# A change to a kernel

A Trainium2 kernel in raw Bass. Each change is traced through the code before it is run; then its result is given, and at the end why.

## The inputs

From the reference program:

~~~python
kernel_name = 'mk_audio_tower_d1_tok_audfeat1024_r4_e1e198'
~~~

The reference program's inputs, by name, type and shape:

~~~text
x: float32 [32, 80, 750]
L0_tok_W: float32 [640, 256]
L0_tok_b: float32 [256]
L0_tok_gamma: float32 [256]
L0_tok_beta: float32 [256]
L0_attn_w_qkv: float32 [768, 256]
L0_attn_w_proj: float32 [256, 256]
L0_attn_b_proj: float32 [256]
L0_ffn_W_router: float32 [8, 256]
L0_ffn_b_router: float32 [8]
L0_ffn_experts_inter: float32 [8, 256, 1024]
L0_ffn_experts_out: float32 [8, 1024, 256]
~~~

## The kernel

This version passes the check below. Parts that the changes do not touch are left out, as marked.

~~~python
from contextlib import ExitStack
import concourse.bass as bass
from concourse import mybir
ALU = mybir.AluOpType
ACT = mybir.ActivationFunctionType
AX = mybir.AxisListType
F32 = mybir.dt.float32
F32R = mybir.dt.float32r
BF16 = mybir.dt.bfloat16
I32 = mybir.dt.int32
U32 = mybir.dt.uint32
P = 128
# ... lines 13 to 15 left out
def words(ap):
    return ap.bitcast(F32)
def need(eng, sem, value):
    if isinstance(value, int) and value <= 0:
        return
    eng.wait_ge(sem, value)
# ... lines 22 to 26 left out
def audio_tower(nc, x, tok_w, tok_b, gamma, beta, wqk_t, wv_t, wp_t, b_proj, wr_t, b_router, w_in, w_out,
                out, tokens_dram, table_dram):
    B, MELS, FRAMES = x.shape
    D = tok_w.shape[2]
    TAPS = tok_w.shape[1]
    HOP = TAPS // 2
    N = (FRAMES - TAPS) // HOP + 1
    PAIRS = B // 2
    NP = 2 * N
    T = 124
    TILES = NP // T
    TOKENS = B * N
    CT = D // P
    HEADS, HS = 16, D // 16
    HT = P // HS
# ... lines 42 to 51 left out
    SCALE = HS ** -0.5
# ... lines 53 to 59 left out
    assert TILES * T == NP and SLOTS >= CAP and HALF <= 512 and CAP * E * 4 >= TOKENS * 5
# ... lines 61 to 65 left out
    with ExitStack() as ctx:
        sems = {}
        def sem(name):
            sems[name] = ctx.enter_context(nc.semaphore(name))
            return sems[name]
        big = ctx.enter_context(nc.sbuf_tensor("big", [P, HT * 2 * CT * NP], F32R))
        RING = 4
        probs_all = ctx.enter_context(nc.sbuf_tensor("probs_all", [P, RING, 4 * N], F32))
# ... lines 74 to 80 left out
        assert CT * INNER == ITILES * D and CT * INNER <= RING * 4 * N and 3 * CT * INNER <= HT * 2 * CT * NP
# ... lines 82 to 84 left out
        with ExitStack() as mem:
            def sb(name, shape, dt=F32):
                return mem.enter_context(nc.sbuf_tensor(name, shape, dt))
            def bank(name):
                return mem.enter_context(nc.psum_tensor(name, [P, 512], F32))
            score = mem.enter_context(nc.psum_tensor("score", [P, 4, 512], F32))
            heads_out = [bank(f"heads_out{i}") for i in range(2)]
            work = [bank(f"work{i}") for i in range(2)]
            ASIDE = NP + 12
            ident = sb("ident", [P, P])
            pick = sb("pick", [P, 4, P])
            before_f = sb("before_f", [P, T])
            before = sb("before", [P, T], BF16)
            ones_b = sb("ones_b", [P, T], BF16)
            expert_id = sb("expert_id", [P, E])
# ... lines 100 to 114 stand in the diff
            bet = sb("bet", [P, D])
            xa = sb("xa", [P, XCOLS], F32R)
            xb = sb("xb", [P, XCOLS], F32R)
            h0 = sb("h0", [P, TILES, D])
            h0_next = sb("h0_next", [P, TILES, D])
            h0_kept = sb("h0_kept", [P, TILES, D])
            xn = sb("xn", [P, TILES, D])
            stats = sb("stats", [P, TILES, 6])
            mv = sb("mv", [P, TILES, 2])
            ve = sb("ve", [P, TILES])
            lnv = sb("lnv", [P, TILES])
            ra = sb("ra", [P, TILES])
# ... lines 127 to 129 left out
            KPAD = N + K0 + P
            xth = sb("xth", [P, CT, KPAD], F32R)
            xtl = sb("xtl", [P, CT, KPAD], F32R)
            q_hl = sb("q_hl", [P, 2, CT, NP], F32R)
            q_diag = big[:].rearrange("p (h s c q) -> p h s c q", h=HT, s=2, c=CT)
            kh = sb("kh", [P, CT, KPAD], F32R)
            kl = sb("kl", [P, CT, KPAD], F32R)
            v = [sb(f"v{i}", [P, 2, 2, HEADS, 2 * HS]) for i in range(2)]
            probs = [probs_all[:, i, :] for i in range(RING)]
            stage = probs_all[:].rearrange("p r q -> p (r q)")[:, 0:TAPS * D]
            flat = big[:]
            mel_wl = flat[:, 0:TAPS * D].rearrange("p (f d) -> p f d", f=TAPS)
# ... lines 142 to 156 stand in the diff
            mv2 = sb("mv2", [P, TILES, 2])
            ve2 = sb("ve2", [P, TILES])
            lnv2 = sb("lnv2", [P, TILES])
            ra2 = sb("ra2", [P, TILES])
            rb2 = sb("rb2", [P, TILES])
            rc2 = sb("rc2", [P, TILES])
            rstd2 = sb("rstd2", [P, TILES])
            x2t = sb("x2t", [P, CT, NP])
            lg = sb("lg", [P, TILES, E])
            top = sb("top", [P, TILES, 8])
            top_at = sb("top_at", [P, TILES, 8], U32)
            topd = sb("topd", [P, TILES, 8])
# ... lines 169 to 185 left out
            patch_w_loaded = sem("patch_w_loaded")
            w_loaded = sem("w_loaded")
            w_stage_free = sem("w_stage_free")
            dve_setup = sem("dve_setup")
            pool_setup = sem("pool_setup")
            mel_moved = sem("mel_moved")
            setup_moved = sem("setup_moved")
# ... lines 193 to 210 left out
            q_spread = [sem(f"q_spread{c}") for c in range(CT)]
            scores_done = sem("scores_done")
            exp_done = sem("exp_done")
            clamp_done = sem("clamp_done")
            ln_done = sem("ln_done")
            max_done = sem("max_done")
            square_done = sem("square_done")
            causal_done = sem("causal_done")
            pv_done = sem("pv_done")
            u_made = sem("u_made")
            den_moved = sem("den_moved")
            inv_made = sem("inv_made")
# ... lines 223 to 230 stand in the diff
            ln2_var = sem("ln2_var")
            ln2_guess = sem("ln2_guess")
            xn2_made = sem("xn2_made")
            h1_stored = sem("h1_stored")
            tokens_stored = sem("tokens_stored")
            x2t_done = sem("x2t_done")
            x2t_made = sem("x2t_made")
            logits_done = sem("logits_done")
            top_ready = sem("top_ready")
            top_exp = sem("top_exp")
            hot_made = sem("hot_made")
            rank_done = sem("rank_done")
# ... lines 243 to 254 left out
            rest_split = sem("rest_split")
# ... lines 256 to 282 left out
                return t[:rows, at:at + HOP * (T - 1) + 1:HOP]
            def frames(n):
                if isinstance(n, int):
                    src = x[2 * n], x[2 * n + 1]
                else:
                    src = [x[bass.ds(2 * n + b, 1)].rearrange("b m t -> (b m) t") for b in range(2)]
                return [(xraw[:MELS, 0:BATCH_COLS], src[0][:, 0:BATCH_COLS]),
                        (xraw[:MELS, BATCH_COLS:MID], src[1][:, 0:BATCH_COLS + HOP]),
                        (xraw[:MELS, MID:MID + MID_HALF], src[0][:, HOP * (T + 1):HOP * (T + 1) + MID_HALF]),
                        (xraw[:MELS, MID + MID_HALF:XCOLS], src[1][:, HOP:HOP + MID_HALF])]
            block = mem.enter_context(nc.Block())
# ... lines 294 to 301 stand in the diff
                sp.dma_start(words(xa[STACK:STACK + 1, :]), words(one_line)).then_inc(mel_moved, 16)
                sp.dma_start(words(xb[STACK:STACK + 1, :]), words(one_line)).then_inc(mel_moved, 16)
                sp.dma_start(wr[:], wr_t.rearrange("(c p) e -> p c e", p=P)).then_inc(w_loaded, 16)
# ... lines 305 to 325 stand in the diff
                def stack(n):
                    h = STACK - MELS
                    sp.wait_ge(xh_made, n)
                    sp.dma_start(words(xa[MELS:STACK, :]), words(xa[0:h, :])).then_inc(x_stacked, 16)
                    sp.dma_start(words(xb[MELS:STACK, :]), words(xa[h:MELS, :])).then_inc(x_stacked, 16)
                def load_x(n2, parts):
                    sp.wait_ge(xl_made, n2)
                    for cols, src in parts:
                        sp.dma_start(cols, src).then_inc(x_loaded, 16)
                def count(value):
                    return value if isinstance(value, int) else sp.snap(value)
                def spread_q(n, ct):
                    wait_apart(sp, qk_lo, n * 4 + 2 * ct + 1, sp_passed)
                    need(sp, scores_done, n * UNITS + 6 * ct - 6)
                    for h in range(HT):
                        sp.dma_start(words(q_diag[HS * h:HS * h + HS, h, :, ct]),
                                     words(q_hl[HS * h:HS * h + HS, :, ct])).then_inc(q_spread[ct], 16)
                def move_den(n):
                    wait_apart(sp, u_made, n * 4 + 4, sp_passed)
                    need(sp, inv_made, n)
                    for g in range(4):
                        h = 4 * g * DEN_CUT
                        sp.dma_start(den[h:h + 4 * DEN_CUT, :], u[HS:P:2 * HS, g, :]).then_inc(den_moved, 16)
                def move_rden(n):
                    wait_apart(sp, inv_made, n + 1, sp_passed)
                    need(sp, spread_done, 4 * n)
                    sp.dma_start(rden[0:HEADS, :], den_inv[:]).then_inc(rden_moved, 16)
                def keep_h0(i):
                    if here(i):
                        if not isinstance(i, int) or i:
                            wait_apart(sp, h1_made, i, sp_passed)
                        sp.wait_ge(h0_next_moved, i * 16 + 16)
                        sp.dma_start(h0_kept[:T], h0_next[:T]).then_inc(h0_kept_moved, 16)
                    if here(i + 1):
                        if here(i):
                            wait_apart(sp, h0_kept_moved, i * 16 + 16, sp_passed)
                        sp.wait_ge(h0_made, i + 2)
# ... lines 363 to 371 left out
                def body(i, parity):
# ... lines 373 to 382 left out
                    if isinstance(i, int) and i == -2:
                        sp.dma_start(stage[:, 0:CT * 2 * D].rearrange("p (c n) -> p c n", c=CT),
                                     wqk_t.rearrange("(c p) n -> p c n", p=P)).then_inc(w_loaded, 16)
# ... lines 386 to 403 left out
            def _(pool):
# ... lines 405 to 416 left out
                made(pool.affine_select(out=pick[:].rearrange("p g (j d) -> p g j d", j=4),
                                        in_=pick[:].rearrange("p g (j d) -> p g j d", j=4),
                                        compare_op=ALU.not_equal, fill=1.0, base=0,
                                        pattern=[[4, 4], [1, 4], [0, 2 * HS]], channel_multiplier=-1))
# ... lines 421 to 428 left out
                def x_lo(n, half):
# ... lines 430 to 432 left out
                    pool.tensor_tensor(xb[:MELS, cols], xraw[:MELS, cols], xa[:MELS, cols].bitcast(F32),
                                       ALU.subtract).then_inc(xl_made, 1)
                def affine(n, beta_too):
# ... lines 436 to 442 left out
                    g = gam[:T].rearrange("p (a d) -> p a d", a=1).broadcast_to([T, TILES, D])
                    pool.tensor_tensor(h0[:T], xn[:T], g, ALU.mult).then_inc(h0_scaled, 1)
                def causal(n, w):
                    ct, b, part = unit(w)
                    buf = probs[w % RING]
                    wait_apart(pool, square_done, n * UNITS + w + 1, pool_passed)
                    if part < 2:
                        a = buf.rearrange("p (h q) -> p h q", h=4)[:, :, 0:K0]
                        pattern = [[0, 4], [1, K0]]
                    else:
                        a = buf[0:K1, 0:HT * K1].rearrange("p (h q) -> p h q", h=HT)
# ... lines 454 to 465 stand in the diff
                        pool.indirect_dma_start(
                            out=table_dram[:, :],
                            out_offset=bass.IndirectOffsetOnAxis(ap=place_i[:T, c, k:k + 1], axis=0),
                            in_=entry[:T, c, k, :], in_offset=None,
                            bounds_check=E * SLOTS - 1, oob_is_err=False).then_inc(listed, 16)
                steps = [
                    (-18.0, lambda n, parity: x_lo(n, 0)),
# ... lines 473 to 482 stand in the diff
                ]
# ... lines 484 to 490 stand in the diff
                    for w in range(UNITS):
                        do(steps, i, parity, w, 0)
                        n, u_ = behind(i, w, 2)
                        if here(n):
                            causal(n, u_)
                        do(steps, i, parity, w, 1)
                walk(pool, body)
                pool.wait_ge(listed, 16 * 2 * TILES * PAIRS)
            @block.scalar
            def _(act):
                act.preload_act_table_set("natural_log_exp_and_others")
                act.wait_ge(pool_setup, 11)
                def x_hi(n, half):
# ... lines 504 to 507 left out
                    act.activation(xa[:MELS, cols], xraw[:MELS, cols], ACT.Copy).then_inc(xh_made, 1)
                def take_tok(n, j):
# ... lines 510 to 513 left out
                    act.activation(xn[:T, 2 * j:2 * j + cols, :].rearrange("p k d -> p (k d)"),
                                   work[j][:T, 0:cols * D], ACT.Copy).then_inc(raw_made, 1)
# ... lines 516 to 525 left out
                def xt_hi(n):
                    for c in range(CT):
# ... lines 528 to 530 left out
                        act.activation(xth[:, c, 0:NP], work[c][:, 0:NP], ACT.Copy).then_inc(xth_made, 1)
                def q_hi(n, ct):
                    act.wait_ge(qk_done, n * 4 + 2 * ct + 1)
                    need(act, q_spread[ct], 16 * HT * n)
                    act.activation(q_hl[:, 0, ct, :], work[0][:, 0:NP], ACT.Copy).then_inc(qk_hi, 1)
                def k_hi(n, ct):
                    act.wait_ge(qk_done, n * 4 + 2 * ct + 2)
                    need(act, scores_done, UNITS * n + 6 * ct - 6)
                    act.activation(kh[:, ct, 0:NP], work[1][:, 0:NP], ACT.Copy).then_inc(qk_hi, 1)
                def take_v(n, parity, b):
# ... lines 541 to 543 left out
                    for kt, rows in ((0, K0), (1, K1)):
                        act.activation(v[parity][:rows, b, kt, :, 0:HS],
                                       work[b][:rows, kt * D:kt * D + D].rearrange("p (h d) -> p h d", h=HEADS),
                                       ACT.Copy).then_inc(v_made, 1)
# ... lines 548 to 552 left out
                    need(act, pv_done, n * UNITS + w + 1 - RING)
                    if unit(w)[2] < 2:
                        src, dst = score[:, s:s + 2, 0:2 * N], whole(w).rearrange("p (a q) -> p a q", a=2)
                    else:
                        src, dst = score[0:K1, s, 0:HT * K1], whole(w)
                    act.activation(dst, src, ACT.Exp, scale=SCALE).then_inc(exp_done, 1)
                def loga(n, w):
                    act.wait_ge(clamp_done, n * UNITS + w + 1)
                    act.activation(whole(w), whole(w), ACT.Ln, bias=1.0).then_inc(ln_done, 1)
                def square(n, w):
                    act.wait_ge(max_done, n * UNITS + w + 1)
                    act.activation(whole(w), whole(w), ACT.Square).then_inc(square_done, 1)
# ... lines 565 to 579 stand in the diff
                        if c == 0:
                            need(act, logits_done, n)
                        act.activation(x2t[:, c, :], work[c][:, 0:NP], ACT.Copy).then_inc(x2t_made, 1)
                def top_exps(n):
                    act.wait_ge(top_ready, n + 1)
                    act.activation(tope[:T], topd[:T], ACT.Exp).then_inc(top_exp, 1)
                steps = [
                    (-20.5, lambda n, parity: x_hi(n, 0)),
                    (-18.5, lambda n, parity: x_hi(n, 1)),
                    (-10.5, lambda n, parity: take_tok(n, 0)),
                    (24.0, lambda n, parity: guess2(n)),
                    (-10.0, lambda n, parity: take_tok(n, 1)),
                    (-9.5, lambda n, parity: guess(n, 0)),
                    (-6.5, lambda n, parity: guess(n, 1)),
                    (-3.5, lambda n, parity: xt_hi(n)),
                    (-2.0, lambda n, parity: q_hi(n, 0)),
                    (-2.0, lambda n, parity: k_hi(n, 0)),
                    (-0.5, lambda n, parity: take_v(n, parity, 0)),
                    (0.5, lambda n, parity: take_v(n, parity, 1)),
                    (2.5, lambda n, parity: q_hi(n, 1)),
# ... lines 600 to 609 stand in the diff
                def body(i, parity):
                    if isinstance(i, int) and i == PAIRS + 1:
                        act.wait_ge(w_here, 32)
                        act.wait_ge(scores_done, UNITS * PAIRS)
                        act.activation(w1h0, w1, ACT.Copy).then_inc(w_hi, 1)
                        act.activation(w2h0, w2, ACT.Copy).then_inc(w_hi, 1)
                    for w in range(UNITS):
                        do(steps, i, parity, w, 0)
                        n, u_ = behind(i, w, 1)
                        if here(n):
                            loga(n, u_)
                        if here(i):
                            expo(i, w)
                        n, u_ = behind(i, w, 2)
                        if here(n):
                            square(n, u_)
                        do(steps, i, parity, w, 1)
                walk(act, body)
            @block.vector
            def _(dve):
                wst = stage[:MELS, :].rearrange("p (f d) -> p f d", f=TAPS)
                links = [0]
                def link(ins):
# ... lines 633 to 650 stand in the diff
                dve.memset(ones_b[:], 1.0).then_inc(dve_setup, 1)
                dve.memset(rden[:], 0.0).then_inc(dve_setup, 1)
                dve.memset(seen[0][:], 0.0).then_inc(dve_setup, 1)
# ... lines 654 to 673 stand in the diff
                        count[0] += 1
                        ins.then_inc(signal, 1)
                        if apart:
                            wait_apart(dve, signal, n * per + count[0], dve_passed)
                        else:
                            dve.wait_ge(signal, n * per + count[0])
                    return step, count
                def mean_var(src, st, m, v_, signal, step):
                    for k in range(TILES):
                        last = dve.bn_stats(st[:T, k, :], src[:T, k, :])
                    step(last, True)
                    for k in range(TILES):
# ... lines 686 to 688 left out
                def newton(v_, a, b, c, r, step):
                    step(dve.tensor_tensor(b[:T], a[:T], a[:T], ALU.mult))
                    step(dve.scalar_tensor_tensor(out=c[:T], in0=b[:T], scalar=-0.5, in1=v_[:T],
                                                  op0=ALU.mult, op1=ALU.mult))
                    step(dve.scalar_tensor_tensor(out=r[:T], in0=c[:T], scalar=1.5, in1=a[:T],
                                                  op0=ALU.add, op1=ALU.mult))
                def normalise(dst, src, m, r):
                    for k in range(TILES):
                        last = dve.tensor_scalar(dst[:T, k, :], src[:T, k, :], m[:T, k, 0:1], r[:T, k:k + 1],
                                                 ALU.subtract, ALU.mult)
# ... lines 699 to 720 left out
                def xt_lo(n):
                    for c in range(CT):
                        dve.wait_ge(xth_made, n * 2 + c + 1)
                        dve.tensor_tensor(xtl[:, c, 0:NP], work[c][:, 0:NP], xth[:, c, 0:NP].bitcast(F32),
                                          ALU.subtract).then_inc(xtl_made, 1)
                def q_lo(n, ct):
                    dve.wait_ge(qk_hi, n * 4 + 2 * ct + 1)
                    dve.tensor_tensor(q_hl[:, 1, ct, :], work[0][:, 0:NP], q_hl[:, 0, ct, :].bitcast(F32),
                                      ALU.subtract).then_inc(qk_lo, 1)
                def k_lo(n, ct):
                    dve.wait_ge(qk_hi, n * 4 + 2 * ct + 2)
                    dve.tensor_tensor(kl[:, ct, 0:NP], work[1][:, 0:NP], kh[:, ct, 0:NP].bitcast(F32),
                                      ALU.subtract).then_inc(qk_lo, 1)
# ... lines 734 to 738 left out
                def soft(n, w):
# ... lines 740 to 742 left out
                        x_, a = score[:, s:s + 2, 0:2 * N], whole(w).rearrange("p (a q) -> p a q", a=2)
                    else:
                        x_, a = score[0:K1, s, 0:HT * K1], whole(w)
                    dve.scalar_tensor_tensor(out=a, in0=x_, scalar=SCALE, in1=a, op0=ALU.mult,
                                             op1=ALU.max).then_inc(max_done, 1)
                def divide(n):
                    step, _ = chain(divide_own, 1, n, 0)
                    dve.wait_ge(den_moved, n * 64 + 64)
                    need(dve, rden_moved, 16 * n)
                    step(dve.tensor_scalar(den_eps[:], den[:], DEN_EPS, None, ALU.add))
                    dve.reciprocal(den_inv[:], den_eps[:]).then_inc(inv_made, 1)
                def scale_heads(n, groups):
                    for g in groups:
                        dve.wait_ge(spread_done, n * 4 + g + 1)
                        dve.tensor_tensor(u[:, g, :], u[:, g, :], work[g % 2][:, 0:NP], ALU.mult).then_inc(attn_made, 1)
                def residual(n):
                    step, _ = chain(residual_own, 2, n, 0)
                    need(dve, h1_stored, 16 * n)
                    need(dve, xn2_made, n)
                    dve.wait_ge(h0_kept_moved, n * 16 + 16)
                    dve.wait_ge(proj_done, n * 2 + 1)
                    dve.tensor_tensor(h1[:T, 0:2, :], work[0][:T, :].rearrange("p (k d) -> p k d", k=2),
                                      h0_kept[:T, 0:2, :], ALU.add).then_inc(proj_taken, 1)
                    dve.wait_ge(proj_done, n * 2 + 2)
                    dve.tensor_tensor(h1[:T, 2, :], work[1][:T, 0:D], h0_kept[:T, 2, :], ALU.add).then_inc(h1_made, 1)
                    dve.wait_ge(h1_made, n + 1)
                    mean_var(h1, stats2, mv2, ve2, ln2_var, step)
                def norm2(n):
                    step, c = chain(norm2_own, 3, n, 0)
# ... lines 772 to 776 left out
                def top_two(n):
                    step, _ = chain(top_own, 3, n, 0)
                    dve.wait_ge(logits_done, n + 1)
                    step(dve.tensor_tensor(lg[:T], work[1][:T, ASIDE:ASIDE + TILES * E].rearrange("p (k e) -> p k e", k=TILES),
# ... lines 781 to 785 left out
                    dve.tensor_tensor(topd[:T], top[:T], top[:T, :, 0:1].broadcast_to([T, TILES, 8]),
                                      ALU.subtract).then_inc(top_ready, 1)
# ... lines 788 to 790 left out
                def weights(n):
# ... lines 792 to 796 left out
                    for j in range(2):
                        last = dve.tensor_tensor(entry[:T, j, :, 1], tope[:T, :, j], trec[:T], ALU.mult)
# ... lines 799 to 804 left out
                    dve.tensor_scalar(token_id[:T], token_id[:T], float(NP), None, ALU.add)
# ... lines 806 to 810 left out
                    for j in range(2):
                        last = dve.tensor_tensor(hot[:T, j], hot[:T, j],
                                                 valid[:T, j, :].rearrange("p (k a) -> p k a", a=1).broadcast_to([T, TILES, E]),
                                                 ALU.mult)
                    step(last)
                    dve.tensor_tensor(hot_b[:T], hot[:T, 0], hot[:T, 1], ALU.add).then_inc(hot_made, 1)
                def read_ranks(n):
                    dve.wait_ge(rank_done, n + 1)
                    dve.tensor_copy(rank[:T], work[1][:T, ASIDE:ASIDE + TILES * E].rearrange("p (k e) -> p k e",
                                                                              k=TILES)).then_inc(rank_read, 1)
                def places(n):
# ... lines 822 to 827 left out
                    for j in range(2):
                        last = dve.tensor_tensor(mine[:T, j], hot[:T, j], rank[:T], ALU.mult)
                    step(last)
                    step(dve.tensor_reduce(place[:T], mine[:T], AX.X, ALU.add))
                    step(dve.tensor_scalar(over[:T], place[:T], float(CAP), BIG, ALU.is_ge, ALU.mult))
                    step(dve.tensor_tensor(place2[:T], place[:T], over[:T], ALU.add))
                    dve.tensor_scalar(over[:T], valid[:T], -BIG, BIG, ALU.mult, ALU.add)
                    for j in range(2):
                        last = dve.scalar_tensor_tensor(out=place[:T, j], in0=at_f[:T, :, j], scalar=float(SLOTS),
                                                        in1=place2[:T, j], op0=ALU.mult, op1=ALU.add)
# ... lines 838 to 862 left out
                def body(i, parity):
                    if isinstance(i, int) and i == PAIRS + 1:
                        dve.wait_ge(w_hi, 1)
                        dve.tensor_tensor(w1l0, w1, words(w1h0), ALU.subtract).then_inc(w_lo, 1)
# ... lines 867 to 877 left out
            def _(pe):
# ... lines 879 to 882 left out
                def tok_tiles(n, tiles):
# ... lines 884 to 889 left out
                    for k in tiles:
                        o = work[k // 2][:T, (k % 2) * D:(k % 2) * D + D]
# ... lines 892 to 895 left out
                def turn(src, c, signal):
                    for k in range(TILES):
                        last = pe.transpose(work[c][:, k * T:k * T + T], src[:T, k, c * P:c * P + P], ident[:T, :T])
                    last.then_inc(signal, 1)
                def turn_x(n):
                    pe.wait_ge(xn_made, n + 1)
                    need(pe, attn_made, 4 * (n - 1))
# ... lines 903 to 910 left out
                def spread_rden(n, groups):
                    for g in groups:
                        if g == 0:
                            pe.wait_ge(rden_moved, 16 * n + 16)
                            pe.wait_ge(qk_lo, upto(4 * n + 8, 4 * PAIRS))
                            need(pe, x2t_made, 2 * n)
                        if g >= 2:
                            pe.wait_ge(attn_made, n * 4 + g - 1)
                        if g == 1:
                            need(pe, top_ready, n)
                        pe.matmul(work[g % 2][:, 0:NP], pick[:, g, :], rden[:], start=True,
# ... lines 922 to 935 stand in the diff
                    pe.wait_ge(x2t_made, n * 2 + 2)
                    for k in range(TILES):
                        last = products(work[1][:T, ASIDE + k * E:ASIDE + k * E + E],
                                        [(x2t[:, c, k * T:k * T + T], wr[:, c, :]) for c in range(CT)])
                    last.then_inc(logits_done, 1)
                def ranks(n):
                    pe.wait_ge(hot_made, n + 1)
                    pe.wait_ge(qk_lo, upto(4 * n + 14, 4 * PAIRS))
                    for k in range(TILES):
                        last = products(work[1][:T, ASIDE + k * E:ASIDE + k * E + E],
                                        [(before[:T, :], hot_b[:T, k, :])] +
# ... lines 947 to 949 left out
                def qk(n, ct, parts):
                    for s in parts:
                        if s == 0:
                            pe.wait_ge(xtl_made, n * 2 + 2)
                        if ct:
                            pe.wait_ge(raw_made, upto(2 * n + 3 + s, 2 * PAIRS))
                        col = (2 * s + ct) * P
                        products(work[s][:, 0:NP],
                                 [(wt[:, c, col:col + P], xt[:, c, 0:NP])
                                  for c in range(CT) for wt, xt in ((qk_wh, xth), (qk_wh, xtl), (qk_wl, xth))]
                                 ).then_inc(qk_done, 1)
                def values(n, b):
# ... lines 962 to 967 left out
                    for kt in range(2):
                        a = keys(b, kt)
                        last = products(work[b][:, kt * D:kt * D + D],
                                        [(xt[:, c, a:a + P], wt[:, c, :])
                                         for c in range(CT) for xt, wt in ((xth, v_wh), (xtl, v_wh), (xth, v_wl))])
                    last.then_inc(v_done, 1)
                def scores(n, w):
                    ct, b, part = unit(w)
                    s = 2 * (w % 2)
                    need(pe, max_done, n * UNITS + w - 1)
                    if w % 6 == 0:
                        pe.wait_ge(qk_lo, n * 4 + 2 * ct + 2)
                        pe.wait_ge(q_spread[ct], n * (16 * HT) + 16 * HT)
                    a = keys(b, part // 2)
                    for j in range(2 if part < 2 else 1):
                        h = part * 4 + 2 * j
                        if part < 2:
                            rhs = [q_diag[:, h:h + 2, x_, ct, b * N:b * N + N] for x_ in range(2)]
                            o = score[:, s + j, 0:2 * N].rearrange("p (h q) -> p h q", h=2)
                        else:
                            rhs = [q_diag[:, :, x_, ct, b * N + K0:b * N + N] for x_ in range(2)]
                            o = score[:, s, 0:HT * K1].rearrange("p (h q) -> p h q", h=HT)
                        last = products(o, [(kh[:, ct, a:a + P], rhs[0]), (kh[:, ct, a:a + P], rhs[1]),
                                            (kl[:, ct, a:a + P], rhs[0])])
                    last.then_inc(scores_done, 1)
                def weigh(n, w, values_at):
                    ct, b, part = unit(w)
                    buf = probs[w % RING]
                    if w == 0:
                        pe.wait_ge(v_made, n * 4 + 4)
                        need(pe, u_made, 4 * n)
                    if w == 6:
                        pe.wait_ge(u_made, n * 4 + 2)
                    wait_apart(pe, causal_done, n * UNITS + w + 1, pe_passed)
                    if part < 2:
                        for j in range(4):
                            last = pe.matmul(heads_out[part][32 * j:32 * j + 32, b * N:b * N + N],
                                             values_at[:, b, 0, HT * ct + 4 * part + j, :], buf[:, j * N:j * N + N],
                                             start=True, stop=False, skip_group_check=True)
                    else:
                        for g in range(2):
                            for j in range(4):
                                h = 4 * g + j
                                last = pe.matmul(heads_out[g][32 * j:32 * j + 32, b * N + K0:b * N + N],
                                                 values_at[0:K1, b, 1, HT * ct + h, :], buf[0:K1, h * K1:h * K1 + K1],
# ... lines 1013 to 1028 left out
                    (-0.5, lambda n, parity: values(n, 1)),
                    (-11.5, lambda n, parity: tok_tiles(n, (0,))),
                    (-11.5, lambda n, parity: tok_tiles(n, (1,))),
                    (-11.5, lambda n, parity: tok_tiles(n, (2,))),
                    (1.5, lambda n, parity: qk(n, 1, (0,))),
                    (1.5, lambda n, parity: qk(n, 1, (1,))),
                    (27.5, lambda n, parity: turn_x2(n)),
                    (27.5, lambda n, parity: logits(n)),
                    (17.5, lambda n, parity: spread_rden(n, (0, 1))),
                    (18.5, lambda n, parity: spread_rden(n, (2, 3))),
                ]
                def body(i, parity):
# ... lines 1041 to 1049 stand in the diff
                        if here(n):
                            weigh(n, u_, v[parity if w >= 3 else 1 - parity])
                        n, u_ = behind(i + 1, w, UNITS - 1)
                        if here(n):
                            scores(n, u_)
                        do(steps, i, parity, w, 1)
                walk(pe, body)
        with ExitStack() as mem:
            def sb(name, shape, dt=F32):
                return mem.enter_context(nc.sbuf_tensor(name, shape, dt))
            def bank(name):
                return mem.enter_context(nc.psum_tensor(name, [P, 512], F32))
# ... lines 1062 to 1145 left out
            def _(act):
                act.preload_act_table_set("natural_log_exp_and_others")
                def weights_hi(n, b):
                    act.wait_ge(w_here, n * 32 + 32)
                    need(act, rows_done, (n - 1) * STILES)
                    act.activation(w1h[b], w1, ACT.Copy).then_inc(w_hi, 1)
                    act.activation(w2h[b], w2, ACT.Copy).then_inc(w_hi, 1)
                def tokens_hi(n, a):
                    for c in range(CT):
# ... lines 1155 to 1157 left out
                        act.activation(gth[:, a, c, :], turned[c][:, 0:HALF], ACT.Copy).then_inc(gt_hi, 1)
# ... lines 1159 to 1176 left out
            def _(dve):
                def weights_lo(n, b, second):
                    dve.wait_ge(w_hi, n * 2 + 1 + second)
                    if second:
                        dve.tensor_tensor(w2l[b], w2, words(w2h[b]), ALU.subtract).then_inc(w_lo, 1)
                    else:
                        dve.tensor_tensor(w1l[b], w1, words(w1h[b]), ALU.subtract).then_inc(w_lo, 1)
                def tokens_lo(n, a):
                    for c in range(CT):
                        dve.wait_ge(gt_hi, n * 4 + a * 2 + c + 1)
                        dve.tensor_tensor(gtl[:, a, c, :], turned[c][:, 0:HALF], gth[:, a, c, :].bitcast(F32),
                                          ALU.subtract).then_inc(gt_lo, 1)
                def relu_lo(n, a):
                    for t in range(ITILES):
                        dve.wait_ge(inner_hi, n * (2 * ITILES) + a * ITILES + t + 1)
                        dve.scalar_tensor_tensor(out=hl[a][:, t, :], in0=inner[t % 4][:, 0:HALF], scalar=0.0,
                                                 in1=words(hh[a][:, t, :]), op0=ALU.max,
                                                 op1=ALU.subtract).then_inc(inner_lo, 1)
                def take_rows(n, b, first, last):
                    for s in range(first, last):
                        dve.wait_ge(rows_done, n * STILES + s + 1)
                        need(dve, added, n * (16 * STILES) - 16 * STILES + 16 * STILES)
                        dve.tensor_scalar(y[:S, s, :], rows[s % 2][:S, 0:D], lists_sb[b][:S, s, 1:2], None,
                                          ALU.mult).then_inc(y_made, 1)
# ... lines 1201 to 1213 left out
                dve.tensor_tensor(w2l[0], w2, words(w2h[0]), ALU.subtract).then_inc(w_lo, 1)
# ... lines 1215 to 1269 left out
def kernel(x, L0_tok_W, L0_tok_b, L0_tok_gamma, L0_tok_beta, L0_attn_w_qkv, L0_attn_w_proj, L0_attn_b_proj,
# ... lines 1271 to 1274 left out
    D = L0_tok_W.shape[1]
# ... lines 1276 to 1280 left out
    wp_t = np.zeros((heads, 2 * hs, D), w_proj.dtype)
    wp_t[:, :hs, :] = w_proj.T.reshape(heads, hs, D)
    given = {
        "x": np.asarray(x),
        "tok_w": np.asarray(L0_tok_W).reshape(mels, taps, D),
        "tok_b": np.asarray(L0_tok_b).reshape(1, D),
# ... lines 1287 to 1290 left out
        "wp_t": wp_t.reshape(heads * 2 * hs, D),
        "b_proj": np.asarray(L0_attn_b_proj).reshape(1, D),
# ... lines 1293 to 1309 left out
~~~

## The check

Each version is built for the chip and then run in the instruction-level simulator with its race detector on. The run must end, and the outputs must be finite and agree with the reference within bounds. A version can fail by a data race, a semaphore race, a deadlock, NaN or inf, wrong values, a read of memory that it has not written, or a refusal by the build. The simulator fills memory that was never written with NaN and refuses most reads of bytes that still belong to an earlier tile. The race detector takes semaphore waits and drains, with what follows from them, as order. Queue order serves between TensorE's matmuls and transposes, except in the row-tile case below; on another engine it does not order a compute instruction's write after an earlier compute instruction's read, whatever the distance. It also counts as data races, when nothing orders them, two engines on one PSUM bank and 32-partition quadrant, reads included; two matmuls from different row tiles of one tiling mode into one bank and quadrant; and two Pool instructions in which different Q7 cores both read or both write the same 16 partitions, the cores being counted from each operand's start partition. A wait on an engine's compute instruction covers its earlier compute instructions. Most reads of SBUF or PSUM bytes last written under another tensor's name are refused, padding included.

## Change 1, to the kernel above

~~~diff
--- before.py
+++ after.py
@@ -100,15 +100,14 @@
             token_id = sb("token_id", [P, TILES])
             mel_wa = sb("mel_wa", [P, TAPS, D], F32R)
             mel_wb = sb("mel_wb", [P, TAPS, D], F32R)
-            bias_raw = sb("bias_raw", [1, 2, D])
+            bias_raw = sb("bias_raw", [1, D])
             qk_wh = sb("qk_wh", [P, CT, 2 * D], F32R)
             qk_wl = sb("qk_wl", [P, CT, 2 * D], F32R)
             v_wh = sb("v_wh", [P, CT, D], F32R)
             v_wl = sb("v_wl", [P, CT, D], F32R)
-            p_wh = sb("p_wh", [P, 4, D], F32R)
-            p_wl = sb("p_wl", [P, 4, D], F32R)
-            p_bias = sb("p_bias", [P, D], F32R)
-            one_rows = sb("one_rows", [P, T], F32R)
+            p_w = sb("p_w", [P, 4, D])
+            p_bias = sb("p_bias", [P, D])
+            one_rows = sb("one_rows", [P, T])
             wr = sb("wr", [P, CT, E])
             br = sb("br", [P, E])
             gam = sb("gam", [P, D])
@@ -142,15 +141,12 @@
             one_line = flat[0:1, TAPS * D:TAPS * D + XCOLS]
             bias_at = TAPS * D + XCOLS
             bias_hl = flat[0:1, bias_at:bias_at + 2 * D].rearrange("p (s d) -> p s d", s=2)
-            p_bias_hl = flat[0:1, bias_at + 2 * D:bias_at + 4 * D].rearrange("p (s d) -> p s d", s=2)
             u = sb("u", [P, 4, NP])
             DEN_CUT = 6
             den = sb("den", [HEADS * DEN_CUT, NP // DEN_CUT])
             den_eps = sb("den_eps", [HEADS * DEN_CUT, NP // DEN_CUT])
             den_inv = sb("den_inv", [HEADS * DEN_CUT, NP // DEN_CUT])
             rden = sb("rden", [P, NP])
-            ah = sb("ah", [P, 4, NP], F32R)
-            al = sb("al", [P, 4, NP], F32R)
             h1 = sb("h1", [P, TILES, D])
             xn2 = sb("xn2", [P, TILES, D])
             stats2 = sb("stats2", [P, TILES, 6])
@@ -223,8 +219,6 @@
             rden_moved = sem("rden_moved")
             spread_done = sem("spread_done")
             attn_made = sem("attn_made")
-            ah_made = sem("ah_made")
-            al_made = sem("al_made")
             proj_done = sem("proj_done")
             proj_taken = sem("proj_taken")
             h1_made = sem("h1_made")
@@ -294,8 +288,7 @@
             @block.sync
             def _(sp):
                 sp.dma_start(stage[:MELS, :], tok_w.rearrange("m f d -> m (f d)")).then_inc(patch_w_loaded, 16)
-                sp.dma_start(bias_raw[:, 0, :], tok_b).then_inc(patch_w_loaded, 16)
-                sp.dma_start(bias_raw[:, 1, :], b_proj).then_inc(patch_w_loaded, 16)
+                sp.dma_start(bias_raw[:], tok_b).then_inc(patch_w_loaded, 16)
                 for cols, src in frames(0):
                     sp.dma_start(cols, src).then_inc(x_loaded, 16)
                 sp.wait_ge(own, 3)
@@ -305,21 +298,18 @@
                 sp.dma_start(br[:], b_router.partition_broadcast(P)).then_inc(w_loaded, 16)
                 sp.dma_start(gam[:], gamma.partition_broadcast(P)).then_inc(w_loaded, 16)
                 sp.dma_start(bet[:], beta.partition_broadcast(P)).then_inc(w_loaded, 16)
-                sp.wait_ge(dve_setup, 4)
+                sp.wait_ge(dve_setup, 3)
                 sp.dma_start(words(mel_wa[MELS:STACK, :, :]), words(mel_wl[0:STACK - MELS, :, :])).then_inc(mel_moved, 16)
                 sp.dma_start(words(mel_wb[MELS:STACK, :, :]), words(mel_wl[STACK - MELS:MELS, :, :])).then_inc(mel_moved, 16)
                 sp.dma_start(words(mel_wa[STACK:STACK + 1, 0, :]), words(bias_hl[:, 0])).then_inc(mel_moved, 16)
                 sp.dma_start(words(mel_wb[STACK:STACK + 1, 0, :]), words(bias_hl[:, 1])).then_inc(mel_moved, 16)
                 def later_setup():
-                    sp.dma_start(words(p_bias[0:1, :]), words(p_bias_hl[:, 0])).then_inc(setup_moved, 16)
-                    sp.dma_start(words(p_bias[1:2, :]), words(p_bias_hl[:, 1])).then_inc(setup_moved, 16)
-                    sp.dma_start(words(one_rows[0:1, :]), words(one_line[:, 0:T])).then_inc(setup_moved, 16)
-                    sp.dma_start(words(one_rows[1:2, :]), words(one_line[:, 0:T])).then_inc(setup_moved, 16)
+                    sp.dma_start(p_bias[0:1, :], b_proj).then_inc(setup_moved, 16)
+                    sp.dma_start(one_rows[0:1, :], words(one_line[:, 0:T])).then_inc(setup_moved, 16)
+                    sp.dma_start(p_w[:], wp_t.rearrange("(c p) n -> p c n", p=P)).then_inc(setup_moved, 16)
                     sp.wait_ge(w_stage_free, 1)
                     sp.dma_start(stage[:, 0:CT * D].rearrange("p (c n) -> p c n", c=CT),
                                  wv_t.rearrange("(c p) n -> p c n", p=P)).then_inc(w_loaded, 16)
-                    sp.dma_start(stage[:, CT * D:CT * D + 4 * D].rearrange("p (c n) -> p c n", c=4),
-                                 wp_t.rearrange("(c p) n -> p c n", p=P)).then_inc(w_loaded, 16)
                     sp.wait_ge(pool_setup, 9)
                     sp.dma_start(table_dram.rearrange("(p n) w -> p (n w)", p=96).bitcast(I32),
                                  blank[:]).then_inc(table_blank, 16)
@@ -454,12 +444,6 @@
                         pattern = [[0, HT], [1, K1]]
                     pool.affine_select(out=a, in_=a, compare_op=ALU.is_ge, fill=0.0, base=0, pattern=pattern,
                                        channel_multiplier=-1).then_inc(causal_done, 1)
-                def attn_lo(n, groups):
-                    for g in groups:
-                        pool.wait_ge(ah_made, n * 4 + g + 1)
-                        if g == 0:
-                            need(pool, proj_done, 2 * n)
-                        pool.tensor_tensor(al[:, g, :], u[:, g, :], ah[:, g, :].bitcast(F32), ALU.subtract).then_inc(al_made, 1)
                 def lists(n, k):
                     wait_apart(pool, place_made, n + 1, pool_passed)
                     for c in range(2):
@@ -473,10 +457,6 @@
                     (-17.5, lambda n, parity: x_lo(n, 1)),
                     (-8.5, lambda n, parity: affine(n, False)),
                     (-7.5, lambda n, parity: affine(n, True)),
-                    (19.0, lambda n, parity: attn_lo(n, (0,))),
-                    (19.0, lambda n, parity: attn_lo(n, (1,))),
-                    (19.0, lambda n, parity: attn_lo(n, (2,))),
-                    (20.0, lambda n, parity: attn_lo(n, (3,))),
                     (38.0, lambda n, parity: lists(n, 0)),
                     (39.0, lambda n, parity: lists(n, 1)),
                     (40.0, lambda n, parity: lists(n, 2)),
@@ -484,7 +464,7 @@
                 def body(i, parity):
                     if isinstance(i, int) and i == -1:
                         pool.wait_ge(mel_moved, 96)
-                        pool.wait_ge(setup_moved, 64)
+                        pool.wait_ge(setup_moved, 48)
                         pool.memset(words(big[:]), 0.0).then_inc(q_cleared, 1)
                     if isinstance(i, int) and i == 3:
                         pool.wait_ge(table_blank, 16)
@@ -565,15 +545,9 @@
                 def take_u(n, ct):
                     act.wait_ge(pv_done, n * UNITS + 6 * ct + 6)
                     if ct == 0:
-                        need(act, al_made, 4 * n)
+                        need(act, proj_done, 2 * n)
                     for j in range(2):
                         act.activation(u[:, 2 * ct + j, :], heads_out[j][:, 0:NP], ACT.Copy).then_inc(u_made, 1)
-                def attn_hi(n, groups):
-                    for g in groups:
-                        act.wait_ge(attn_made, n * 4 + g + 1)
-                        if g == 0:
-                            need(act, proj_done, 2 * n)
-                        act.activation(ah[:, g, :], u[:, g, :], ACT.Copy).then_inc(ah_made, 1)
                 def x2t_copy(n):
                     for c in range(CT):
                         act.wait_ge(x2t_done, n * 2 + c + 1)
@@ -600,10 +574,6 @@
                     (2.5, lambda n, parity: k_hi(n, 1)),
                     (9.0, lambda n, parity: take_u(n, 0)),
                     (15.0, lambda n, parity: take_u(n, 1)),
-                    (18.5, lambda n, parity: attn_hi(n, (0,))),
-                    (18.5, lambda n, parity: attn_hi(n, (1,))),
-                    (19.5, lambda n, parity: attn_hi(n, (2,))),
-                    (19.5, lambda n, parity: attn_hi(n, (3,))),
                     (28.0, lambda n, parity: x2t_copy(n)),
                     (30.5, lambda n, parity: top_exps(n)),
                 ]
@@ -633,18 +603,15 @@
                     links[0] += 1
                     ins.then_inc(own, 1)
                     dve.wait_ge(own, links[0])
-                link(dve.memset(p_bias[:].bitcast(F32), 0.0))
-                link(dve.memset(one_rows[:].bitcast(F32), 0.0))
+                link(dve.memset(p_bias[:], 0.0))
+                link(dve.memset(one_rows[:], 0.0))
                 link(dve.memset(one_line.bitcast(F32), 1.0))
-                dve.wait_ge(patch_w_loaded, 16 * 3)
+                dve.wait_ge(patch_w_loaded, 16 * 2)
                 link(dve.tensor_copy(mel_wa[:MELS], wst))
-                link(dve.tensor_copy(bias_hl[:, 0, :], bias_raw[:, 0, :]))
-                link(dve.tensor_copy(p_bias_hl[:, 0, :], bias_raw[:, 1, :]))
+                link(dve.tensor_copy(bias_hl[:, 0, :], bias_raw[:]))
                 dve.tensor_tensor(mel_wl[:MELS], wst, mel_wa[:MELS].bitcast(F32), ALU.subtract).then_inc(dve_setup, 1)
                 dve.tensor_copy(mel_wb[:MELS], wst).then_inc(dve_setup, 1)
-                dve.tensor_tensor(bias_hl[:, 1, :], bias_raw[:, 0, :], bias_hl[:, 0, :].bitcast(F32),
-                                  ALU.subtract).then_inc(dve_setup, 1)
-                dve.tensor_tensor(p_bias_hl[:, 1, :], bias_raw[:, 1, :], p_bias_hl[:, 0, :].bitcast(F32),
+                dve.tensor_tensor(bias_hl[:, 1, :], bias_raw[:], bias_hl[:, 0, :].bitcast(F32),
                                   ALU.subtract).then_inc(dve_setup, 1)
                 for t in (xth, xtl, kh, kl):
                     dve.memset(t[:, :, NP:KPAD].bitcast(F32), 0.0).then_inc(dve_setup, 1)
@@ -654,20 +621,17 @@
                 dve.memset(seen_b[:], 0.0).then_inc(dve_setup, 1)
                 dve.wait_ge(pool_setup, 9)
                 dve.tensor_copy(before[:], before_f[:]).then_inc(dve_setup, 1)
-                SETUP = 13
+                SETUP = 12
                 dve.wait_ge(dve_setup, SETUP)
                 def split_rest():
                     sv = stage[:, 0:CT * 2 * D].rearrange("p (c n) -> p c n", c=CT)
                     dve.wait_ge(w_loaded, 16 * 5)
                     link(dve.tensor_copy(qk_wh[:], sv))
                     dve.tensor_tensor(qk_wl[:], sv, qk_wh[:].bitcast(F32), ALU.subtract).then_inc(w_stage_free, 1)
-                    dve.wait_ge(w_loaded, 16 * 7)
+                    dve.wait_ge(w_loaded, 16 * 6)
                     sv2 = stage[:, 0:CT * D].rearrange("p (c n) -> p c n", c=CT)
-                    sv3 = stage[:, CT * D:CT * D + 4 * D].rearrange("p (c n) -> p c n", c=4)
                     link(dve.tensor_copy(v_wh[:], sv2))
-                    link(dve.tensor_copy(p_wh[:], sv3))
                     dve.tensor_tensor(v_wl[:], sv2, v_wh[:].bitcast(F32), ALU.subtract).then_inc(rest_split, 1)
-                    dve.tensor_tensor(p_wl[:], sv3, p_wh[:].bitcast(F32), ALU.subtract).then_inc(rest_split, 1)
                 def chain(signal, per, n, done):
                     count = [done]
                     def step(ins, apart=False):
@@ -922,14 +886,13 @@
                                   stop=True).then_inc(spread_done, 1)
                 def project(n, tiles):
                     if 0 in tiles:
-                        pe.wait_ge(al_made, n * 4 + 4)
+                        pe.wait_ge(attn_made, n * 4 + 4)
                         pe.wait_ge(qk_lo, upto(4 * n + 10, 4 * PAIRS))
                     for k in tiles:
                         o = work[k // 2][:T, (k % 2) * D:(k % 2) * D + D]
                         sl = slice(k * T, k * T + T)
                         last = products(o, [(one_rows[:, :], p_bias[:])] +
-                                        [(a[:, g, sl], wt[:, g, :]) for g in range(4)
-                                         for a, wt in ((ah, p_wh), (al, p_wh), (ah, p_wl))])
+                                        [(u[:, g, sl], p_w[:, g, :]) for g in range(4)])
                         if k:
                             last.then_inc(proj_done, 1)
                 def logits(n):
@@ -1041,9 +1004,9 @@
                     for w in range(UNITS):
                         do(steps, i, parity, w, 0)
                         if isinstance(i, int) and (i, w) == (-1, 8):
-                            pe.wait_ge(rest_split, 2)
+                            pe.wait_ge(rest_split, 1)
                             pe.wait_ge(q_cleared, 1)
-                            pe.wait_ge(setup_moved, 64)
+                            pe.wait_ge(setup_moved, 48)
                         if isinstance(i, int) and (i, w) == (PAIRS + 1, 11):
                             ranks(PAIRS - 1)
                         n, u_ = behind(i, w, 3)
~~~

### Trace

**Step 1. The hunks in order.**
- Tiles: `bias_raw` becomes `[1, D]`. `p_wh`/`p_wl` become one F32 `p_w` `[P, 4, D]`. `p_bias` and `one_rows` become F32.
- `p_bias_hl`, `ah` and `al` go, as do the semaphores `ah_made` and `al_made`.
- SP: two `patch_w_loaded` DMAs instead of three, and `dve_setup` waited at 3. `later_setup` sends `p_bias`, `one_rows` and `p_w` on `setup_moved`. The `wp_t` staging on `w_loaded` goes.
- Pool: `attn_lo` and its four steps go; `setup_moved` is waited at 48.
- Act: `take_u` needs `proj_done` 2n instead of `al_made` 4n; `attn_hi` and its steps go.
- DVE: the setup copies shrink, `SETUP` is 12, `w_loaded` is waited at 16 * 6, and `rest_split` has one increment.
- PE: `project` waits for `attn_made` 4n + 4 and multiplies `u` by `p_w`. The waits are `rest_split` 1 and `setup_moved` 48.

**Step 2. Setup counts.** Do the new constants match the increments?
- `patch_w_loaded`: `stage` and `bias_raw` give 32, and DVE waits for 32.
- `dve_setup`: `mel_wl`, `mel_wb` and `bias_hl[:, 1]` make 3. Four memsets of `xth, xtl, kh, kl` make 7. `ones_b`, `rden`, `seen[0]`, `seen_b` and `before` make 12, which equals `SETUP`.
- `w_loaded`: `wr`, `br`, `gam`, `bet` and `wqk_t` make 5 DMAs and `wv_t` makes 6. The waits are 16 * 5 and 16 * 6.
- `setup_moved`: three DMAs make 48. `mel_moved` still gets six, 96.
- `rest_split`: one increment, waited at 1.

Any further wait on these in lines that are left out cannot be judged.

**Step 3. The new operands.** Who writes `p_w`, `p_bias` and `one_rows` before `project` reads them? `p_w` is filled whole by its DMA. The other two are zeroed by `link(dve.memset(p_bias[:], 0.0))` and the next line. SP passes `sp.wait_ge(own, 3)` before writing row 0 of each, so those writes are ordered after the memsets. PE passes `pe.wait_ge(setup_moved, 48)` at (-1, 8), and 48 is the full count of all three DMAs. Row 0 gives 1 * `b_proj` and the other rows give 0. All operands of `project` are now plain F32, as `x2t` and `wr` are in `logits`. The output sits in PSUM with at most 2D columns per bank, unchanged.

**Step 4. `big` cleared under a reader.** `pool.memset(words(big[:]), 0.0)` overwrites `one_line`, `mel_wl` and `bias_hl`. Their last readers are DMAs counted by `mel_moved` 96 and `setup_moved` 48, both waited for by Pool just before. The DVE accesses come before `dve_setup` 3, on which SP's DMAs rest. Ordered.

**Step 5. `u` overwritten while read.** `u` is now the stationary operand of `project`, so its slot is held longer. `take_u(n, 0)` waits for `proj_done` 2n. Each `project` increments for k = 1 and k = 2, so 2n means that `project(n - 1)` has finished with `u`. `take_u(n, 1)` follows on the same Act queue after that wait. No write-after-read race remains. The price is that Act now stops until PE's `project(n - 1)` has run, and whether that can happen needs following.

**Step 6. What `project` waits for.** Take n = 0. `project` waits for `attn_made` 4 and then `pe.wait_ge(qk_lo, upto(4 * n + 10, 4 * PAIRS))`, that is `qk_lo` 10 once `PAIRS` is at least 3. Each pair gives four `qk_lo` increments in the order q_lo ct 0, k_lo ct 0, q_lo ct 1, k_lo ct 1. Pairs 0 and 1 give 8, so the tenth is `k_lo(2, 0)`. That one waits with `dve.wait_ge(qk_hi, n * 4 + 2 * ct + 2)`, here 8 + 0 + 2 = 10. The tenth `qk_hi` is Act's `k_hi(2, 0)`.

**Step 7. Where Act issues these.** `UNITS` is 12: six units per ct (`6 * ct + 6`) and two ct values. The step `(9.0, ... take_u(n, 0))` puts `take_u(1, 0)` at unit 12 + 9 = 21, which is pair iteration 1, slot 9. The step `(-2.0, ... k_hi(n, 0))` puts `k_hi(2, 0)` at 24 - 2 = 22, iteration 1, slot 10. The slot reading agrees with other lines: `weigh` runs three units behind, so unit 5 runs at slot 8, and `take_u(n, 0)` at slot 9 waits for `pv_done` n * 12 + 6.

So Act's program has `take_u(1, 0)` before `k_hi(2, 0)`. The Trainium skill's PSUM page says the ScalarE queue is strict FIFO, so a blocked wait in `take_u` holds `k_hi` back.

**Step 8. Closing the cycle.** `take_u(1, 0)` waits for `need(act, proj_done, 2 * n)`, `proj_done` 2. That needs `project(0)`. `project(0)` waits for `qk_lo` 10, from `k_lo(2, 0)`, which waits for `qk_hi` 10, from `k_hi(2, 0)`, which stands on Act behind `take_u(1, 0)`. None can go.

Does the omitted place of `project` in PE's step list matter? It does not, as its wait on `qk_lo` is inside the function, wherever it stands.

Could the old wait have closed the same loop? `al_made` 4 came from Pool's `attn_lo(0, (3,))` at 20.0, which for n = 0 needed only `ah_made`. That came from `attn_hi` at 19.5 on Act, before slot 21. So `u` was released without `project`, and the pair `ah`/`al` carried the data over the later wait.

**Step 9. A second path.** `weigh(1, 6)` runs at slot 9 of iteration 1 and waits with `pe.wait_ge(u_made, n * 4 + 2)`, that is 6, from `take_u(1, 0)`. PE's own queue therefore stops there as well if `project(0)` stands later. Its offset is in lines left out, so this path is supporting only.

**Step 10. Does the cap save it?** `upto` limits the value to `4 * PAIRS`. For 2 pairs it would be 8, and the cycle of step 8 would not close for n = 0. `PAIRS` is `B // 2`, and x is [32, 80, 750], so there are 16 pairs. With three or more pairs the cycle arises at the first reuse of `u`.

**Step 11. Weighing.** Setup counts, operands and the ordering of `u` hold. Space only falls. The fault is the new dependence of `take_u(n, 0)` on `project(n - 1)`, which itself needs an Act instruction behind `take_u(n, 0)`. It does not depend on timing, and pair 0's outputs are not complete by then, so no wrong value is met first. The forecast is a hang with Act, DVE and PE waiting on each other.

Verdict before the run: it deadlocks (chance of passing: 4 in 100).

### Result

The version deadlocked.

~~~text
DeadlockException: Deadlock detected!
simulate(): machine quiescent with 21 timeline(s) still parked — deadlock:
  core 0 I-163: parked on SemWait { wait: SyncWait { sync_type: semaphore, id: 126, ant_name: Some("qk_lo"), wait_mode: sem_ge_imm, wait_value: Some(9), wait_reg: None }, receive_overhead_ns: 0 }
  core 0 I-1989: parked on SemWait { wait: SyncWait { sync_type: semaphore, id: 144, ant_name: Some("proj_done"), wait_mode: sem_ge_imm, wait_value: Some(2), wait_reg: None }, receive_overhead_ns: 8 }
  core 0 I-4302: parked on SemWait { wait: SyncWait { sync_type: semaphore, id: 133, ant_name: Some("ln_done"), wait_mode: sem_ge_imm, wait_value: Some(21), wait_reg: None }, receive_overhead_ns: 7 }
[cut]
~~~

## Trying a fix

Step 8 found this cycle. `proj_done` 2 is `take_u(1, 0)` on Act; `qk_lo` 9 is SP's `spread_q(2, 0)`; `ln_done` 21 needs `loga(1, 8)`, behind `take_u`. The product needs its own tensor, so that `u` is released by `attn_made`, without `project`.

~~~diff
--- before.py
+++ after.py
@@ -143,4 +143,5 @@
             bias_hl = flat[0:1, bias_at:bias_at + 2 * D].rearrange("p (s d) -> p s d", s=2)
             u = sb("u", [P, 4, NP])
+            u_scaled = sb("u_scaled", [P, 4, NP])
             DEN_CUT = 6
             den = sb("den", [HEADS * DEN_CUT, NP // DEN_CUT])
@@ -546,5 +547,5 @@
                     act.wait_ge(pv_done, n * UNITS + 6 * ct + 6)
                     if ct == 0:
-                        need(act, proj_done, 2 * n)
+                        need(act, attn_made, 4 * n)
                     for j in range(2):
                         act.activation(u[:, 2 * ct + j, :], heads_out[j][:, 0:NP], ACT.Copy).then_inc(u_made, 1)
@@ -719,5 +720,7 @@
                     for g in groups:
                         dve.wait_ge(spread_done, n * 4 + g + 1)
-                        dve.tensor_tensor(u[:, g, :], u[:, g, :], work[g % 2][:, 0:NP], ALU.mult).then_inc(attn_made, 1)
+                        if g == 0:
+                            need(dve, proj_done, 2 * n)
+                        dve.tensor_tensor(u_scaled[:, g, :], u[:, g, :], work[g % 2][:, 0:NP], ALU.mult).then_inc(attn_made, 1)
                 def residual(n):
                     step, _ = chain(residual_own, 2, n, 0)
@@ -893,5 +896,5 @@
                         sl = slice(k * T, k * T + T)
                         last = products(o, [(one_rows[:, :], p_bias[:])] +
-                                        [(u[:, g, sl], p_w[:, g, :]) for g in range(4)])
+                                        [(u_scaled[:, g, sl], p_w[:, g, :]) for g in range(4)])
                         if k:
                             last.then_inc(proj_done, 1)
~~~

`take_u` now waits only for the earlier `scale_heads`. Its new `proj_done` wait needs `project(n - 1)`, which likely precedes `spread_rden(n, ...)` on PE, since `turn_x2` at 27.5 needs its result. `qk_lo` 4n + 6 comes from `k_lo(n + 1, 0)`, likely earlier on DVE. One F32 tensor replaces the removed `ah` and `al`, so space fits. The remaining risk is left-out offsets, or a later fault that the hang hid. Chance of passing: 87 in 100.

The patched version passed the check.

The run confirms that the hang is gone; the patched version was not run on a chip. The patch cures the fault: the product has its own tensor. It brings back one tensor in place of `ah` and `al`, and `scale_heads` now waits for the previous `project`. Its place on PE was guessed. "`take_u` now waits only for the earlier `scale_heads`" is false: `act.wait_ge(pv_done, n * UNITS + 6 * ct + 6)` remains.

## Why change 1 failed

The deciding rule is that a wait at the head of an in-order queue also holds back every later increment of that engine. Strict FIFO for ScalarE is in the Trainium skill's PSUM page, and its page on hangs names unsatisfiable semaphore waits as a cause. Before the change, the separate copies let `take_u(n, 0)` refill `u` without `project(n - 1)`. A chip would hang too (not run).

The trace in hindsight. The forecast of a deadlock was right. Step 8 decided it, with step 7's slots 21 and 22. The printed messages show Act's wait for `proj_done` 2, but PE's own parked wait is not among them, so they do not tell whether PE stood in `project(0)` or in `weigh(1, 6)`. Step 6 took `upto` as a minimum and step 7 took the slot order of `do`, both left out.

Step 10 took the number of pairs from the shape of x. The parked wait for `qk_lo` agrees with at least three pairs, since of the printed waits only `spread_q(2, 0)` asks for that value, and two pairs would give only 8. Step 9's second path stays open, because `project`'s offset is not shown; the patched version removes it as well, as `take_u(n, 0)` no longer waits for `project(n - 1)`.

To carry over. When a change removes a copy and makes a buffer's refill wait for a later consumer, follow that consumer's own waits back and check that none needs an instruction queued behind the refill on the same in-order engine.
